# A change to a kernel

A Trainium2 kernel in raw Bass. Each change is traced through the code before it is run; then its result is given, and at the end why.

## The inputs

The reference program's inputs, by name, type and shape:

~~~text
L0_attn_x: float32 [4, 1024, 128]
L0_attn_W1: float32 [128, 256]
L0_attn_b1: float32 [256]
L0_attn_W2: float32 [128, 256]
L0_attn_b2: float32 [256]
L0_attn_conv_w: float32 [256, 4]
L0_attn_conv_b: float32 [256]
L0_attn_A_log: float32 [256, 16]
L0_attn_x_proj_w: float32 [256, 96]
L0_attn_dt_proj_w: float32 [64, 256]
L0_attn_dt_proj_b: float32 [256]
L0_attn_D_skip: float32 [256]
L0_attn_Wo: float32 [256, 128]
L0_attn_bo: float32 [128]
L0_ffn_router_w: float32 [8, 128]
L0_ffn_gate_w: float32 [8, 352, 128]
L0_ffn_up_w: float32 [8, 352, 128]
L0_ffn_down_w: float32 [8, 128, 352]
L0_c: float32 [4, 128]
L0_wmod: float32 [128, 768]
~~~

## The kernel

This version passes the check below. Parts that the changes do not touch are left out, as marked.

~~~python
from contextlib import ExitStack
import concourse.bass as bass
from concourse import mybir
fp32 = mybir.dt.float32
fp32r = mybir.dt.float32r
int32 = mybir.dt.int32
ALU = mybir.AluOpType
ACT = mybir.ActivationFunctionType
AX = mybir.AxisListType
ds = bass.ds
P = 128
BATCH, SEQ, HID = 4, 1024, 128
MLP, NSTATE, DTRANK, CONVK = 256, 16, 64, 4
EXPERTS, INTER, TOPK = 8, 352, 2
NTOK = BATCH * SEQ
HALVES = MLP // P
BANK = 512
CH = SEQ // P
SEG = SEQ // BANK
LN_EPS = 1e-5
PROJ = DTRANK + 2 * NSTATE
GAPS = 2 * NSTATE
RING, DA_SLOTS, C_SLOTS = 4, 4, 2
# ... lines 24 to 35 stand in the diff
def value(eng, count):
    return count if isinstance(count, int) else eng.snap(eng.to_reg(count))
def adaln_kernel(nc, xT_d, w1_d, w2_d, wo_d, xproj_d, dtw_d, alog_d, conv_d, cols_d, bo_d, router_d,
                 gate_d, up_d, down_d, cT_d, wmod_d, outT_d, xs_d, ys_d):
    ctx = ExitStack()
    with ctx:
        def sb(name, shape, dt=fp32):
            return ctx.enter_context(nc.sbuf_tensor(name, shape, dt))
        def sem(name):
            return ctx.enter_context(nc.semaphore(name))
        xT = sb("xT", [P, NTOK])
# ... lines 47 to 66 left out
        mod = sb("mod", [P, 6, BATCH])
        modt = sb("modt", [P, 2, BATCH])
# ... lines 69 to 77 stand in the diff
        h2r = sb("h2r", [P, CH, HID])
        PADW = SEQ + P
        ubm = sb("ubm", [P, HALVES * PADW])
        z = sb("z", [P, HALVES, SEQ])
        ROWW = HALVES * SEQ
# ... lines 83 to 85 left out
        gate = sb("gate", [P, 2, HALVES, SEQ])
# ... lines 87 to 99 left out
        chosen = sb("chosen", [P, TOPK, RW])
        both = sb("both", [P, RW])
        picked = sb("picked", [P, TOPK, RW])
        HEAD = CH // 2
# ... lines 104 to 120 stand in the diff
        yg = z
        o_sb = sq
        v_sb = z
        e_sb = ubm[:, 0:HALVES * SEQ].rearrange("p (a s) -> p a s", a=HALVES)
        w_sb = ysb[:, :, :].rearrange("p c m -> p (c m)").rearrange("p (a s) -> p a s", a=HALVES)
        lw_sb = xcsq
        wmod = ring[:, 0, 0, 0:6 * P].rearrange("p (k m) -> p k m", k=6)
# ... lines 128 to 134 stand in the diff
        xs, xsT, ob = tiles_of(odd, 0, XS_SLOTS), tiles_of(odd, 4 * P, 2), tiles_of(odd, 6 * P, XS_SLOTS)
        innerT = tiles_of(odd, 10 * P, 2, NIN * P)
        th, sg, inner = (tiles_of(ubm, 2 * k * INTER, 2, INTER) for k in range(3))
        mix = xc.rearrange("p (c h) -> p c h", h=HID)
# ... lines 139 to 143 left out
        PBC = [bank(4), bank(5)]
        PF = bank(6, 2)
        PX, PU, PI, PO, PM = bank(0)[:, 0:P], bank(3), bank(4), bank(5)[:, 0:P], bank(7)
# ... lines 147 to 155 left out
        zeroed = sem("zeroed")
        setup = sem("setup")
        siluc_ready, mod_filled, mod_step, a_exp = (sem(n) for n in ("siluc_ready", "mod_filled", "mod_step", "a_exp"))
# ... lines 159 to 164 left out
        pad_clear, conv_step = sem("pad_clear"), [sem(f"conv_step{a}") for a in range(HALVES)]
        tanhz_ready, u_ready = sem("tanhz_ready"), sem("u_ready")
        av_ready, e_ready, lw_ready, w_ready, lost_ready, softplus_step, delta_ready, du_ready = (
            sem(n) for n in ("av_ready", "e_ready", "lw_ready", "w_ready", "lost_ready", "softplus_step", "delta_ready",
                             "du_ready"))
        b_filled, dbu_ready, c_filled, c_copied, da_ready, scanned, prod_ready, dve_prod_ready, summed = (
# ... lines 171 to 190 stand in the diff
        def scattered_before(eng, b):
            if isinstance(b, int):
                wait(eng, table_written, writes(b))
            else:
                eng.wait_ge(prod_ready, (b + 1) * NSTATE + 1)
        def on_dve(b, n):
            return isinstance(b, int) and b == BATCH - 1 and n in DVE_PRODUCTS
        def wait_product(eng, b, n):
# ... lines 199 to 204 left out
            else:
                own = sum(on_dve(b, m) for m in range(n))
                eng.wait_ge(prod_ready, b * NSTATE + n + 1 - own)
        def each_gap(b, work):
            for gap in range(GAPS):
                work(gap, b)
        def rows(first, inside, last, eng):
            first(0)
# ... lines 213 to 241 stand in the diff
            sp.dma_start(wmod, wmod_d.rearrange("h (k m) -> h k m", k=6)).then_inc(loaded["c"], 16)
            sp.dma_start(bo[:, :], bo_d).then_inc(loaded["c"], 16)
            sp.dma_start(xT[:, 0:SEQ], xT_d[:, 0:SEQ]).then_inc(loaded_x[0], 16)
            sp.dma_start(w1[:, :], w1_d).then_inc(loaded["attn"], 16)
            sp.dma_start(w2[:, :], w2_d).then_inc(loaded["attn"], 16)
            sp.dma_start(wo[:, :, :], wo_d.rearrange("(a p) m -> p a m", p=P)).then_inc(loaded["attn"], 16)
            sp.dma_start(xproj[:, :, :], xproj_d.rearrange("(a p) m -> p a m", p=P)).then_inc(loaded["attn"], 16)
            sp.dma_start(dtw[:, :], dtw_d).then_inc(loaded["attn"], 16)
            sp.dma_start(A[:, :, :], alog_d.rearrange("(a p) m -> p a m", p=P)).then_inc(loaded["attn"], 16)
            sp.dma_start(conv[:, :, :], conv_d.rearrange("(a p) m -> p a m", p=P)).then_inc(loaded["attn"], 16)
            sp.dma_start(cols[:, :, :], cols_d.rearrange("p (k a) -> p k a", k=5)).then_inc(loaded["attn"], 16)
            sp.dma_start(router[:, :], router_d).then_inc(loaded["attn"], 16)
# ... lines 254 to 309 stand in the diff
                                    pattern=[[1, P]], channel_multiplier=-1).then_inc(setup, 1)
            nc.gpsimd.affine_select(out=before[:, :, :], in_=before[:, :, :], compare_op=ALU.is_gt, fill=0.0, base=0,
                                    pattern=[[1, EXPERTS], [-1, EXPERTS]], channel_multiplier=0).then_inc(setup, 1)
# ... lines 313 to 319 stand in the diff
                    c = gap - 23
                    for j in range(TOPK):
                        i = j * CH + c
                        table_ = xs_d[int(isinstance(b, int) and b == BATCH - 1)]
# ... lines 324 to 329 stand in the diff
                    step = b * NSTATE + n
                    if not on_dve(b, n):
                        pool.wait_ge(scanned, (step + 1) * HALVES)
                        pool.wait_ge(c_copied, (step + 1) * SEG)
                        nc.gpsimd.tensor_tensor(ring[:, n % RING], ring[:, n % RING],
                                                Csb[:, n % C_SLOTS, :].unsqueeze(1).to_broadcast([P, HALVES, SEQ]),
                                                ALU.mult).then_inc(prod_ready, 1)
                    for gap in (2 * n, 2 * n + 1):
                        if tail_b is not None:
                            tail(gap, tail_b)
# ... lines 340 to 354 stand in the diff
                return nc.tensor.matmul(out, lhsT, rhs, start=start, stop=stop)
            def turn(out, block_in, start=True):
                return nc.tensor.matmul(out, block_in, ident[0:block_in.shape[0], 0:block_in.shape[0]],
                                        is_transpose=True, start=start, stop=True, skip_group_check=True)
# ... lines 359 to 364 left out
            def mean(b, k):
                def work():
                    for g in range(SEG):
                        last = product(PF[:, g * BANK:(g + 1) * BANK], mean_w[:, :], xT[:, ds(b * SEQ + g * BANK, BANK)])
                    return last
                fill(f"mean{k}", b, work)
            def var(b, k):
                pe.wait_ge(sq_ready[k], b + 1)
                def work():
                    for c in range(CH):
                        last = product(PF[:, c:c + 1], sq[:, c * P:(c + 1) * P], mean_w[:, 0:1])
                    return last
                fill(f"var{k}", b, work)
            def rstd(b, k):
                pe.wait_ge(rstd_ready[k], b + 1)
                def work():
                    for c in range(CH):
                        last = turn(PF[:, c * P:(c + 1) * P], small[:, 5, c:c + 1].to_broadcast([P, P]))
# ... lines 383 to 518 left out
            for k in range(6):
                last = product(PBC[0][:, k * BATCH:(k + 1) * BATCH], wmod[:, k, :], siluc[:, :])
# ... lines 521 to 523 left out
            pe.wait_ge(mod_step, MOD_STEPS)
            each_gap(0, front)
            fill_b(0, 0)
            rows(lambda b: scan(b, None, b + 1), lambda b: scan(b, b - 1, b + 1), lambda b: scan(b, b - 1, None), pe)
            for n in (NSTATE - 2, NSTATE - 1):
# ... lines 529 to 535 stand in the diff
                if held in ahead_of:
                    return ahead_of.pop(held)
                return pe.value_load(expert[0:1, ds(k, 1)], min_val=0, max_val=EXPERTS - 1)
            def gate_up(k, par, e):
                pe.wait_ge(xt_read, k + 1)
                wait(pe, sg_ready, k - 1)
# ... lines 542 to 544 left out
            def turn_inner(k, par):
                pe.wait_ge(inner_ready, k + 1)
                wait(pe, it_read, k)
                for c, (i0, w) in enumerate(INNER):
                    last = turn(PI[0:w, c * P:(c + 1) * P], inner[:, par % 2, i0:i0 + w])
                last.then_inc(it_filled, 1)
            def down(k, par, e):
# ... lines 552 to 554 left out
                wait(pe, o_read, k)
                for c, (i0, w) in enumerate(INNER):
# ... lines 557 to 573 stand in the diff
                    e_down = expert_of(k - 3, "down")
                if not static or k + 1 < TILES:
                    slot = (par + 1) % XS_SLOTS
                    extra = 1 if par + 1 == XS_SLOTS else 0
                    pe.wait_ge(xs_loaded[slot], 16 * (rnd + extra + 1))
                    wait(pe, xt_read, k + 1)
                    turn(PX, xs[:, slot, :]).then_inc(xt_filled, 1)
                if not static or 0 <= k - 3 < TILES:
                    down(k - 3, par - 3, e_down)
                if not static or k < TILES:
                    gate_up(k, par, e_gate)
                if par % XS_SLOTS < XS_SLOTS - 1 or (static and k >= TILES - 1):
                    if not static or k + 1 < TILES:
                        ahead_of["gate"] = expert_of(k + 1, None)
                    if not static or 0 <= k - 2 < TILES:
                        ahead_of["down"] = expert_of(k - 2, None)
                if not static or 0 <= k - 1 < TILES:
# ... lines 591 to 597 stand in the diff
                act.wait_ge(read[f"mean{k}"], b + 1)
                nc.scalar.activation(sq, xc, ACT.Square).then_inc(sq_ready[k], 1)
# ... lines 600 to 604 left out
            def modulate(b, k):
                count = value(act, b + 1)
# ... lines 607 to 665 left out
            def tail(gap, b):
# ... lines 667 to 669 left out
                if gap == 9:
                    count = value(act, b + 1)
# ... lines 672 to 681 left out
                if gap == 18:
                    act.wait_ge(route, b * 12 + 2)
# ... lines 684 to 690 stand in the diff
                if front_b is not None:
                    front(gap, front_b)
                if tail_b is not None:
                    tail(gap, tail_b)
            def decays(b, n):
                for a in range(HALVES):
                    free = value(act, (b * NSTATE + n) * HALVES + a - DA_SLOTS + 1)
                    row = value(act, b + 1)
# ... lines 699 to 728 left out
            def tile(k, par, rnd):
                static = isinstance(k, int)
                if not static or k < TILES:
                    act.wait_ge(g_filled, k + 1)
                    wait(act, sg_ready, k - 1)
                    nc.scalar.activation(th[:, par % 2, :], PG(par)[:, 0:INTER], ACT.Tanh, scale=0.5
                                         ).then_inc(tanh_ready, 1)
                if not static or 0 <= k - 1 < TILES:
# ... lines 737 to 748 stand in the diff
            def center(b, k):
                dve.wait_ge(filled[f"mean{k}"], b + 1)
                V.tensor_tensor(xc, xT[:, ds(b * SEQ, SEQ)], PF, ALU.subtract).then_inc(read[f"mean{k}"], 1)
            def variance(b, k):
                dve.wait_ge(filled[f"var{k}"], b + 1)
                V.tensor_scalar(small[:, 0, :], PF[:, 0:CH], LN_EPS, None, ALU.add).then_inc(read[f"var{k}"], 1)
# ... lines 755 to 820 left out
            def tail(gap, b):
                step = [b * 12]
                def then(ins):
                    ins.then_inc(route, 1)
                    step[0] = step[0] + 1
                    dve.wait_ge(route, step[0])
# ... lines 827 to 849 left out
                if gap == 19:
# ... lines 851 to 855 left out
                    shape = [P, CH, EXPERTS, EXPERTS]
# ... lines 857 to 867 left out
                if gap == 21:
                    dve.wait_ge(route, b * 12 + 12)
                    V.scalar_tensor_tensor(picked[:, :, :], chosen[:, :, :], 0.5,
                                           prob[:, :].unsqueeze(1).to_broadcast([P, TOPK, RW]), ALU.mult, ALU.mult
                                           ).then_inc(wsum, 1)
                    dve.wait_ge(wsum, b + 1)
                    V.reduce_sum(wsel[:, ds(b, 1), :].rearrange("p b (j c) -> p (b j) c", c=CH),
# ... lines 875 to 882 stand in the diff
                    dve.wait_ge(place, s[0])
                dve.wait_ge(filled["prefix"], b + 1)
# ... lines 885 to 926 stand in the diff
                if tail_b is not None:
                    tail(gap, tail_b)
            def scan(b, tail_b, front_b):
                dve.wait_ge(du_ready, b + 1)
                for n in range(NSTATE):
                    step = b * NSTATE + n
                    wait(dve, summed, step - RING + 1)
                    for g in range(SEG):
                        cut = slice(g * BANK, (g + 1) * BANK)
# ... lines 936 to 945 left out
                    if on_dve(b, n):
                        dve.wait_ge(scanned, (step + 1) * HALVES)
                        dve.wait_ge(c_copied, (step + 1) * SEG)
                        V.tensor_tensor(ring[:, n % RING], ring[:, n % RING],
                                        Csb[:, n % C_SLOTS, :].unsqueeze(1).to_broadcast([P, HALVES, SEQ]), ALU.mult
                                        ).then_inc(dve_prod_ready, 1)
# ... lines 952 to 976 stand in the diff
            for a in range(HALVES):
                V.tensor_scalar(Ddiag[:, a, :], ident[:, :], cols[:, 4, a:a + 1], None, ALU.mult).then_inc(mod_step, 1)
            V.tensor_scalar(b2half[:, :], cols[:, 1, :], 0.5, None, ALU.mult).then_inc(mod_step, 1)
            dve.wait_ge(a_exp, 1)
            V.tensor_scalar(A[:, :, :], A[:, :, :], -1.0, None, ALU.mult).then_inc(mod_step, 1)
# ... lines 982 to 988 left out
            def tile(k, par, rnd):
                static = isinstance(k, int)
                if not static or k + 1 < TILES:
                    turned(k + 1, par + 1)
                if not static or 0 <= k - 3 < TILES:
                    slot = (par - 3) % XS_SLOTS
                    dve.wait_ge(o_filled, k - 2)
                    wait(dve, ys_stored[slot], 16 * (rnd + (-1 if par < 3 else 0)))
                    V.tensor_copy(ob[:, slot, :], PO).then_inc(o_read, 1)
                if not static or k < TILES:
                    dve.wait_ge(tanh_ready, k + 1)
                    wait(dve, inner_ready, k - 1)
                    V.scalar_tensor_tensor(sg[:, par % 2, :], th[:, par % 2, :], 1.0, PG(par)[:, 0:INTER], ALU.add, ALU.mult
                                           ).then_inc(sg_ready, 1)
                    dve.wait_ge(sg_ready, k + 1)
# ... lines 1004 to 1030 stand in the diff
    from concourse import mybir as mb
    from concourse.bass_utils import run_bass_kernel_spmd
    a = {k: np.asarray(v) for k, v in inputs.items()}
    at, ff = "L0_attn_", "L0_ffn_"
# ... lines 1035 to 1045 left out
    }
    arrays = {f"in_{k}": np.ascontiguousarray(v) for k, v in arrays.items()}
# ... lines 1048 to 1057 stand in the diff
~~~

## The check

Each version is built for the chip and then run in the instruction-level simulator with its race detector on. The run must end, and the outputs must be finite and agree with the reference within bounds. A version can fail by a data race, a semaphore race, a deadlock, NaN or inf, wrong values, a read of memory that it has not written, or a refusal by the build. The simulator fills memory that was never written with NaN and refuses most reads of bytes that still belong to an earlier tile. The race detector takes semaphore waits and drains, with what follows from them, as order. Queue order serves between TensorE's matmuls and transposes, except in the row-tile case below; on another engine it does not order a compute instruction's write after an earlier compute instruction's read, whatever the distance. It also counts as data races, when nothing orders them, two engines on one PSUM bank and 32-partition quadrant, reads included; two matmuls from different row tiles of one tiling mode into one bank and quadrant; and two Pool instructions in which different Q7 cores both read or both write the same 16 partitions, the cores being counted from each operand's start partition. A wait on an engine's compute instruction covers its earlier compute instructions. Most reads of SBUF or PSUM bytes last written under another tensor's name are refused, padding included.

## Change 1, to the kernel above

~~~diff
--- before.py
+++ after.py
@@ -24,12 +24,16 @@
 INNER = [(c * P, min(P, INTER - c * P)) for c in range(-(-INTER // P))]
 NIN = len(INNER)
 XS_SLOTS = 4
-ROW_TILES = -(-(TOPK * SEQ // P + EXPERTS - 1) // XS_SLOTS) * XS_SLOTS
-ROW_SLOTS = ROW_TILES * P
-TILES = BATCH * ROW_TILES
+SHARED = BATCH - 1
+def tiles_for(rows):
+    return -(-(rows * TOPK * SEQ // P + EXPERTS - 1) // XS_SLOTS) * XS_SLOTS
+SHARED_TILES, LAST_TILES = tiles_for(SHARED), tiles_for(1)
+TILES = SHARED_TILES + LAST_TILES
+REGION = SHARED * SEQ + P
+SPARE_TILES = SHARED_TILES - SHARED * TOPK * SEQ // P
+MIX_STEP = SHARED_TILES + 6
 TAIL_GAP = 4
 DVE_PRODUCTS = (6, 10, 13, 15)
-COMBINE_LAG = 20
 def wait(eng, signal, count):
     if not (isinstance(count, int) and count <= 0):
         eng.wait_ge(signal, count)
@@ -69,9 +73,12 @@
         gabo = sb("gabo", [P, BATCH])
         gahalf = sb("gahalf", [P, BATCH])
         before = sb("before", [P, EXPERTS, EXPERTS])
-        tile_i = sb("tile_i", [P, ROW_TILES], int32)
-        tile_f = sb("tile_f", [P, ROW_TILES])
-        rowbase = sb("rowbase", [P, 1])
+        tile_i = sb("tile_i", [P, SHARED_TILES], int32)
+        tile_f = sb("tile_f", [P, SHARED_TILES])
+        lane_i = sb("lane_i", [P, 1], int32)
+        lane_f = sb("lane_f", [P, 1])
+        region_f = sb("region_f", [P, EXPERTS])
+        zeros = sb("zeros", [P, HID])
         xcsq = sb("xcsq", [P, 2, SEQ])
         xc, sq = xcsq[:, 0, :], xcsq[:, 1, :]
         hT = sb("hT", [P, SEQ])
@@ -104,17 +111,23 @@
         sums = sb("sums", [P, 2, HEAD + CH, EXPERTS])
         ntile_i = sb("ntile_i", [P, EXPERTS], int32)
         ntile = sb("ntile", [P, EXPERTS])
+        firsts = sb("firsts", [P, EXPERTS])
         starts = sb("starts", [P, EXPERTS])
         ends = sb("ends", [P, EXPERTS])
         pairs8 = sb("pairs8", [P, EXPERTS, EXPERTS])
         slot_f = sb("slot_f", [P, RW])
         pos_f = sb("pos_f", [P, TOPK * CH])
         pos = sb("pos", [P, TOPK * CH], int32)
-        pos_all = sb("pos_all", [P, BATCH, TOPK * CH], int32)
-        pos_g = sb("pos_g", [P, TOPK * CH], int32)
+        pos_all = sb("pos_all", [P, SHARED * TOPK * CH])
+        pos_g = sb("pos_g", [P, BATCH * TOPK * CH], int32)
+        free = sb("free", [P, EXPERTS])
+        shift = sb("shift", [P, SHARED * TOPK * CH * EXPERTS])
+        moved = sb("moved", [P, SHARED * TOPK * CH])
+        pad = sb("pad", [P, EXPERTS], int32)
+        tile_row = sb("tile_row", [P, SHARED_TILES], int32)
         wsel = sb("wsel", [P, BATCH, TOPK * CH])
-        past = sb("past", [P, ROW_TILES * EXPERTS])
-        expert_f = sb("expert_f", [P, ROW_TILES])
+        past = sb("past", [P, SHARED_TILES * EXPERTS])
+        expert_f = sb("expert_f", [P, SHARED_TILES])
         expert = sb("expert", [P, TILES], int32)
         ubv = ubm[:, :].rearrange("p (a s) -> p a s", a=HALVES)
         ub, ubpad = ubv[:, :, P - CONVK + 1:], ubv[:, :, P - CONVK + 1:P]
@@ -128,7 +141,8 @@
         gate_w = stream[:, 0:EXPERTS * INTER]
         up_w = stream[:, EXPERTS * INTER:2 * EXPERTS * INTER]
         down_w = dA[:, :, :].rearrange("p r s -> p (r s)")[:, 0:NIN * EXPERTS * HID].rearrange("p (c m) -> p c m", c=NIN)
-        gath = gate[:, :, :, :].rearrange("p r a s -> p r (a s)").rearrange("p r (j h) -> p r j h", h=HID)
+        gath = gate[:, :, :, :].rearrange("p r a s -> p (r a s)").rearrange("p (q j h) -> p q j h", j=TOPK, h=HID)
+        GATH_SLOTS = 2 * ROWW // (TOPK * HID)
         def tiles_of(area, at, count, width=P):
             return area[:, at:at + count * width].rearrange("p (k h) -> p k h", k=count)
         odd = stream[:, 3 * ROWW:]
@@ -171,20 +185,21 @@
             sem(n) for n in ("b_filled", "dbu_ready", "c_filled", "c_copied", "da_ready", "scanned", "prod_ready", "dve_prod_ready",
                              "summed"))
         y_out, x1_ready = sem("y_out"), sem("x1_ready")
-        route, prob_exp, chosen_ready, pos_ready, table_written, table_cleared, rowstep, wsum, wsel_ready, place, table = (
-            sem(n) for n in ("route", "prob_exp", "chosen_ready", "pos_ready", "table_written", "table_cleared", "rowstep",
-                             "wsum", "wsel_ready", "place", "table"))
+        route, prob_exp, chosen_ready, pos_ready, pos_kept, table_written, table_cleared, rowstep, wsum, wsel_ready, place, table, group, padded = (
+            sem(n) for n in ("route", "prob_exp", "chosen_ready", "pos_ready", "pos_kept", "table_written", "table_cleared", "rowstep",
+                             "wsum", "wsel_ready", "place", "table", "group", "padded"))
         xs_loaded = [sem(f"xs_loaded{k}") for k in range(XS_SLOTS)]
         xt_filled, xt_read, g_filled, u_filled, tanh_ready, sg_ready, inner_ready, it_filled, it_read, o_filled, o_read = (
             sem(n) for n in ("xt_filled", "xt_read", "g_filled", "u_filled", "tanh_ready", "sg_ready", "inner_ready",
                              "it_filled", "it_read", "o_filled", "o_read"))
         ys_stored = [sem(f"ys_stored{k}") for k in range(XS_SLOTS)]
-        gathered = [sem(f"gathered{c}") for c in range(CH)]
-        pos_back, mixed, mt_filled, mt_read, stored = (
-            sem(n) for n in ("pos_back", "mixed", "mt_filled", "mt_read", "stored"))
+        gathered = [sem(f"gathered{k}") for k in range(GATH_SLOTS)]
+        mixed, mt_filled, mt_read, stored = (
+            sem(n) for n in ("mixed", "mt_filled", "mt_read", "stored"))
         ATTN_LOADS = 9
-        SETUP = 8
-        MOD_STEPS = 18
+        SETUP = 9
+        PAD_STEP, GROUP_STEPS = 1, 20
+        MOD_STEPS = 20
         block = ctx.enter_context(nc.Block())
         def writes(b):
             return 16 * b * TOPK * CH
@@ -213,29 +228,23 @@
             with eng.Fori(1, BATCH - 1) as b:
                 inside(b)
             last(BATCH - 1)
-        def tile_schedule(eng, tile, beside, opened, combine):
-            rounds = TILES // XS_SLOTS
-            at = -(-(GAPS - TAIL_GAP) // 2 // XS_SLOTS)
-            for t in range(at * XS_SLOTS):
+        def tile_schedule(eng, tile, beside, combine):
+            opening = -(-(GAPS - TAIL_GAP) // 2 // XS_SLOTS)
+            closing = MIX_STEP // XS_SLOTS
+            for t in range(opening * XS_SLOTS):
                 for gap in (TAIL_GAP + 2 * t, TAIL_GAP + 2 * t + 1):
                     if gap < GAPS:
                         beside(gap, BATCH - 1)
                 tile(t, t % XS_SLOTS, t // XS_SLOTS)
-            opened()
-            for b in range(BATCH - 1):
-                until = -(-((b + 1) * ROW_TILES + COMBINE_LAG) // XS_SLOTS)
-                with eng.Fori(at, until) as i:
-                    for k in range(XS_SLOTS):
-                        tile(i * XS_SLOTS + k, k, i)
-                combine(b)
-                at = until
-            if at < rounds - 1:
-                with eng.Fori(at, rounds - 1) as i:
-                    for k in range(XS_SLOTS):
-                        tile(i * XS_SLOTS + k, k, i)
-            for k in range(XS_SLOTS + 3):
-                tile((rounds - 1) * XS_SLOTS + k, k, rounds - 1)
-            combine(BATCH - 1)
+            with eng.Fori(opening, closing) as i:
+                for k in range(XS_SLOTS):
+                    tile(i * XS_SLOTS + k, k, i)
+            for t in range(closing * XS_SLOTS, MIX_STEP + BATCH * CH + 4):
+                if t < TILES + 3:
+                    rnd = min(t // XS_SLOTS, TILES // XS_SLOTS - 1)
+                    tile(t, t - rnd * XS_SLOTS, rnd)
+                if t >= MIX_STEP:
+                    combine(t - MIX_STEP)
         @block.sync
         def _(sp):
             sp.dma_start(cT[:, :], cT_d).then_inc(loaded["c"], 16)
@@ -254,56 +263,59 @@
             for b in range(1, BATCH):
                 sp.dma_start(xT[:, b * SEQ:(b + 1) * SEQ], xT_d[:, b * SEQ:(b + 1) * SEQ]).then_inc(loaded_x[b], 16)
             sp.wait_ge(zeroed, 1)
-            for b in range(BATCH):
-                table_, at = xs_d[b // (BATCH - 1)], b % (BATCH - 1) * ROW_SLOTS
-                sp.dma_start(table_[at:at + ROW_SLOTS, :].rearrange("(k p) h -> p k h", p=P),
-                             h2r[:, 0:1, :].to_broadcast([P, ROW_TILES, HID])).then_inc(table_cleared, 16)
+            for table_, first, n in ((xs_d[1], 0, LAST_TILES), (xs_d[0], EXPERTS * REGION, SPARE_TILES)):
+                sp.dma_start(table_[first:first + n * P, :].rearrange("(k p) h -> p k h", p=P),
+                             zeros[:, :].unsqueeze(1).to_broadcast([P, n, HID])).then_inc(table_cleared, 16)
             sp.wait_ge(summed, (BATCH - 1) * NSTATE + 1)
             sp.dma_start(gate_w, gate_d).then_inc(loaded["gateup"], 16)
             sp.dma_start(up_w, up_d).then_inc(loaded["gateup"], 16)
             sp.wait_ge(scanned, BATCH * NSTATE * HALVES)
-            sp.wait_ge(table_written, writes(BATCH - 1))
-            rounds, row_rounds = TILES // XS_SLOTS, ROW_TILES // XS_SLOTS
-            def load(i, k, last_row):
+            sp.wait_ge(table_written, writes(SHARED))
+            sp.wait_ge(padded, 16 * EXPERTS)
+            sp.wait_ge(group, GROUP_STEPS)
+            rounds, shared_rounds = TILES // XS_SLOTS, SHARED_TILES // XS_SLOTS
+            def load(i, k, shared):
+                t = i * XS_SLOTS + k
+                row = (sp.value_load(tile_row[0:1, ds(t, 1)], min_val=0, max_val=EXPERTS * REGION + (SPARE_TILES - 1) * P)
+                       if shared else (t - SHARED_TILES) * P)
                 if not isinstance(i, int) or i > 0:
-                    sp.wait_ge(xt_filled, i * XS_SLOTS + (k + 1 - XS_SLOTS))
-                first = (BATCH - 1) * ROW_TILES if last_row else 0
-                sp.dma_start(xs[:, k, :], xs_d[int(last_row)][ds((i * XS_SLOTS + k - first) * P, P), :]
-                             ).then_inc(xs_loaded[k], 16)
+                    sp.wait_ge(xt_filled, t + (1 - XS_SLOTS))
+                sp.dma_start(xs[:, k, :], xs_d[1 - shared][ds(row, P), :]).then_inc(xs_loaded[k], 16)
             for k in range(XS_SLOTS):
-                load(0, k, False)
+                load(0, k, True)
             for c, (i0, k) in enumerate(INNER):
                 sp.dma_start(down_w[0:k, c, :].rearrange("i (e h) -> i e h", e=EXPERTS),
                              down_d.rearrange("(e i) h -> i e h", e=EXPERTS)[i0:i0 + k, :, :]).then_inc(loaded["down"], 16)
-            def store(i, k, b):
-                sp.wait_ge(o_read, i * XS_SLOTS + (k + 1))
-                sp.dma_start(ys_d[b][ds((i * XS_SLOTS + k - b * ROW_TILES) * P, P), :], ob[:, k, :]
+            def store(i, k, shared):
+                t = i * XS_SLOTS + k
+                sp.wait_ge(o_read, t + 1)
+                sp.dma_start(ys_d[1 - shared][ds((t if shared else t - SHARED_TILES) * P, P), :], ob[:, k, :]
                              ).then_inc(ys_stored[k], 16)
             for k in range(XS_SLOTS):
-                load(1, k, False)
-            last_load = (BATCH - 1) * row_rounds - 2
-            cuts = sorted({b * row_rounds for b in range(BATCH)} | {last_load, rounds - 2})
+                load(1, k, True)
+            cuts = [0, shared_rounds - 2, shared_rounds, rounds - 2]
             for first, end in zip(cuts, cuts[1:]):
-                if first == last_load:
+                if first == shared_rounds - 2:
                     sp.wait_ge(table_written, writes(BATCH))
                 with sp.Fori(first, end) as i:
                     for k in range(XS_SLOTS):
-                        load(i + 2, k, first >= last_load)
-                        store(i, k, first // row_rounds)
+                        load(i + 2, k, first < shared_rounds - 2)
+                        store(i, k, first < shared_rounds)
             for i in (rounds - 2, rounds - 1):
                 for k in range(XS_SLOTS):
-                    store(i, k, BATCH - 1)
+                    store(i, k, False)
             for k in range(XS_SLOTS):
                 sp.wait_ge(ys_stored[k], 16 * (TILES // XS_SLOTS))
         @block.gpsimd
         def _(pool):
-            nc.gpsimd.memset(h2r[:, :, :], 0.0).then_inc(zeroed, 1)
+            nc.gpsimd.memset(zeros[:, :], 0.0).then_inc(zeroed, 1)
             nc.gpsimd.memset(ident[:, :], 0.0).then_inc(setup, 1)
             nc.gpsimd.memset(below[:, :], 1.0).then_inc(setup, 1)
             nc.gpsimd.memset(before[:, :, :], 1.0).then_inc(setup, 1)
             nc.gpsimd.memset(ones[:, :], 1.0).then_inc(setup, 1)
-            nc.gpsimd.iota(tile_i[:, :], pattern=[[1, ROW_TILES]], base=0, channel_multiplier=0).then_inc(setup, 1)
-            pool.wait_ge(setup, 5)
+            nc.gpsimd.iota(tile_i[:, :], pattern=[[1, SHARED_TILES]], base=0, channel_multiplier=0).then_inc(setup, 1)
+            nc.gpsimd.iota(lane_i[:, :], pattern=[[1, 1]], base=0, channel_multiplier=1).then_inc(setup, 1)
+            pool.wait_ge(setup, 6)
             nc.gpsimd.affine_select(out=ident[:, :], in_=ident[:, :], compare_op=ALU.not_equal, fill=1.0, base=0,
                                     pattern=[[-1, P]], channel_multiplier=1).then_inc(setup, 1)
             nc.gpsimd.affine_select(out=below[:, :], in_=below[:, :], compare_op=ALU.is_gt, fill=0.0, base=0,
@@ -313,7 +325,7 @@
             def tail(gap, b):
                 if gap == 23:
                     row = value(pool, b + 1)
-                    pool.wait_ge(table_cleared, 16 * BATCH)
+                    pool.wait_ge(table_cleared, 16 * 2)
                     pool.wait_ge(pos_ready, row)
                     pool.wait_ge(read["rows"], row)
                 if 23 <= gap < 23 + CH:
@@ -324,6 +336,11 @@
                         nc.gpsimd.indirect_dma_start(table_, bass.IndirectOffsetOnAxis(ap=pos[:, i:i + 1], axis=0),
                                                      h2r[:, c, :], None).then_inc(table_written, 16)
                 if gap == GAPS - 1:
+                    if isinstance(b, int) and b == SHARED - 1:
+                        pool.wait_ge(group, PAD_STEP)
+                        for e in range(EXPERTS):
+                            nc.gpsimd.indirect_dma_start(xs_d[0], bass.IndirectOffsetOnAxis(ap=pad[:, e:e + 1], axis=0),
+                                                         zeros[:, :], None).then_inc(padded, 16)
                     pool.wait_ge(table_written, writes(b + 1))
             def scan(b, tail_b):
                 for n in range(NSTATE):
@@ -340,15 +357,19 @@
             rows(lambda b: scan(b, None), lambda b: scan(b, b - 1), lambda b: scan(b, b - 1), pool)
             each_gap(BATCH - 1, tail)
             for b in range(BATCH):
-                pool.wait_ge(table_written, writes(BATCH))
-                for k in range(XS_SLOTS):
-                    pool.wait_ge(ys_stored[k], 16 * (ROW_TILES // XS_SLOTS) * (b + 1))
-                pool.wait_ge(pos_back, b + 1)
-                wait(pool, mixed, b * TOPK * CH)
-                for i in [j * CH + c for c in range(CH) for j in range(TOPK)]:
-                    nc.gpsimd.indirect_dma_start(gath[:, 0, i, :], None, ys_d[b],
-                                                 bass.IndirectOffsetOnAxis(ap=pos_g[:, i:i + 1], axis=0)
-                                                 ).then_inc(gathered[i % CH], 16)
+                shared = b < SHARED
+                if b in (0, SHARED):
+                    for k in range(XS_SLOTS):
+                        pool.wait_ge(ys_stored[k], 16 * ((SHARED_TILES if shared else TILES) // XS_SLOTS))
+                    pool.wait_ge(group, GROUP_STEPS)
+                    pool.wait_ge(rowstep, 1)
+                for c in range(CH):
+                    wait(pool, mixed, TOPK * (b * CH + c + 1 - GATH_SLOTS))
+                    for j in range(TOPK):
+                        i = (b * TOPK + j) * CH + c
+                        nc.gpsimd.indirect_dma_start(gath[:, (b * CH + c) % GATH_SLOTS, j, :], None, ys_d[1 - shared],
+                                                     bass.IndirectOffsetOnAxis(ap=pos_g[:, i:i + 1], axis=0)
+                                                     ).then_inc(gathered[(b * CH + c) % GATH_SLOTS], 16)
         @block.tensor
         def _(pe):
             def product(out, lhsT, rhs, start=True, stop=True):
@@ -529,7 +550,7 @@
                 add_state(BATCH - 1, n)
             before_fill[0] = (read["prefix"], READS["prefix"] * (BATCH - 1))
             pe.wait_ge(loaded["gateup"], 32)
-            pe.wait_ge(table, 4 * (BATCH - 1))
+            pe.wait_ge(group, GROUP_STEPS)
             pe.wait_ge(y_out, BATCH)
             ahead_of = {}
             def expert_of(k, held):
@@ -557,17 +578,19 @@
                     last = product(PO, innerT[0:w, par % 2, c * P:(c + 1) * P],
                                    down_w[0:w, c, ds(e * HID, HID)], c == 0, c == NIN - 1)
                 last.then_inc(o_filled, 1)
-            def combine(b):
-                if b == BATCH - 3:
-                    pe.wait_ge(table, 4 * BATCH)
-                for g in range(SEG):
-                    wait(pe, mt_read, b * SEG + g)
-                    pe.wait_ge(mixed, (b * SEG + g + 1) * (CH // SEG * TOPK))
+            def combine(m):
+                h, rest = divmod(m, CH // SEG)
+                if rest == 0 and 1 <= h <= BATCH * SEG:
+                    h -= 1
+                    wait(pe, mt_read, h)
+                    pe.wait_ge(mixed, (h + 1) * (CH // SEG * TOPK))
                     for c in range(CH // SEG):
-                        last = turn(PM[:, c * P:(c + 1) * P], mix[:, g * (CH // SEG) + c, :])
+                        last = turn(PM[:, c * P:(c + 1) * P], mix[:, h % SEG * (CH // SEG) + c, :])
                     last.then_inc(mt_filled, 1)
             def tile(k, par, rnd):
                 static = isinstance(k, int)
+                if static and k == MIX_STEP // XS_SLOTS * XS_SLOTS:
+                    pe.wait_ge(table, 3)
                 if not static or k < TILES:
                     e_gate = expert_of(k, "gate")
                 if not static or 0 <= k - 3 < TILES:
@@ -591,7 +614,7 @@
                     turn_inner(k - 1, par - 1)
             pe.wait_ge(xs_loaded[0], 16)
             turn(PX, xs[:, 0, :]).then_inc(xt_filled, 1)
-            tile_schedule(pe, tile, tail, lambda: None, combine)
+            tile_schedule(pe, tile, tail, combine)
         @block.scalar
         def _(act):
             def square(b, k):
@@ -684,7 +707,7 @@
                     nc.scalar.activation(prob[:, :], prob[:, :], ACT.Exp).then_inc(prob_exp, 1)
                 if gap == 19:
                     act.wait_ge(filled["rows"], b + 1)
-                    act.wait_ge(table_cleared, 16 * BATCH)
+                    act.wait_ge(table_cleared, 16 * 2)
                     scattered_before(act, b)
                     nc.scalar.copy(h2r[:, :, :].rearrange("p c h -> p (c h)"), PF).then_inc(read["rows"], 1)
             def gap_work(gap, tail_b, front_b):
@@ -737,12 +760,14 @@
                     act.wait_ge(it_filled, k)
                     wait(act, o_filled, k - 2)
                     nc.scalar.copy(innerT[:, (par - 1) % 2, :], PI[:, 0:NIN * P]).then_inc(it_read, 1)
-            def send(b):
-                act.wait_ge(mt_read, (b + 1) * SEG)
-                act.dma_start(outT_d[:, b * SEQ:(b + 1) * SEQ], xT[:, b * SEQ:(b + 1) * SEQ]).then_inc(stored, 16)
-            tile_schedule(act, tile, tail, lambda: None, lambda b: send(b - 1) if b else None)
-            send(BATCH - 1)
-            act.wait_ge(stored, 16 * BATCH)
+            def combine(m):
+                h, rest = divmod(m - 3, CH // SEG)
+                if rest == 0 and 1 <= h <= BATCH * SEG:
+                    act.wait_ge(mt_read, h)
+                    cut = slice((h - 1) * BANK, h * BANK)
+                    act.dma_start(outT_d[:, cut], xT[:, cut]).then_inc(stored, 16)
+            tile_schedule(act, tile, tail, combine)
+            act.wait_ge(stored, 16 * BATCH * SEG)
         @block.vector
         def _(dve):
             V = nc.vector
@@ -875,8 +900,17 @@
                                  picked[:, :, :].rearrange("p j (c e) -> p j c e", e=EXPERTS), AX.X).then_inc(wsel_ready, 1)
                 if gap == 23:
                     positions(b)
+            def tile_places(total, then):
+                then(V.tensor_scalar(ntile_i[:, :], total, float(P - 1), None, ALU.add))
+                then(V.tensor_scalar(ntile_i[:, :], ntile_i[:, :], P.bit_length() - 1, None, ALU.arith_shift_right))
+                then(V.tensor_copy(ntile[:, :], ntile_i[:, :]))
+                then(V.tensor_tensor(pairs8[:, :, :], before[:, :, :],
+                                     ntile[:, :].unsqueeze(1).to_broadcast([P, EXPERTS, EXPERTS]), ALU.mult))
+                then(V.reduce_sum(firsts[:, :], pairs8[:, :, :], AX.X))
+                then(V.tensor_tensor(ends[:, :], firsts[:, :], ntile[:, :], ALU.add))
             def positions(b):
-                s = [b * 14]
+                last = isinstance(b, int) and b == BATCH - 1
+                s = [b * 8]
                 def then(ins):
                     ins.then_inc(place, 1)
                     s[0] = s[0] + 1
@@ -885,42 +919,70 @@
                 V.tensor_copy(by_expert(slot_f[:, :]), by_expert(PF[:, 0:RW])).then_inc(read["prefix"], 1)
                 V.tensor_copy(sums[:, 0, HEAD:, :], by_expert(PF[:, BANK:BANK + RW])).then_inc(read["prefix"], 1)
                 dve.wait_ge(read["prefix"], 2 * (b + 1))
-                for i, shift in enumerate((1, 2, 4)):
+                for i, shift_ in enumerate((1, 2, 4)):
                     then(V.tensor_tensor(sums[:, (i + 1) % 2, HEAD:, :], sums[:, i % 2, HEAD:, :],
-                                         sums[:, i % 2, HEAD - shift:HEAD - shift + CH, :], ALU.add))
+                                         sums[:, i % 2, HEAD - shift_:HEAD - shift_ + CH, :], ALU.add))
                 total = sums[:, 1, HEAD + CH - 1, :]
-                then(V.tensor_scalar(ntile_i[:, :], total, float(P - 1), None, ALU.add))
-                then(V.tensor_scalar(ntile_i[:, :], ntile_i[:, :], 7, None, ALU.arith_shift_right))
-                then(V.tensor_copy(ntile[:, :], ntile_i[:, :]))
-                then(V.tensor_tensor(pairs8[:, :, :], before[:, :, :],
-                                     ntile[:, :].unsqueeze(1).to_broadcast([P, EXPERTS, EXPERTS]), ALU.mult))
-                then(V.reduce_sum(starts[:, :], pairs8[:, :, :], AX.X))
-                then(V.tensor_tensor(ends[:, :], starts[:, :], ntile[:, :], ALU.add))
-                then(V.tensor_scalar(starts[:, :], starts[:, :], float(P), rowbase[:, 0:1], ALU.mult, ALU.add))
+                if last:
+                    tile_places(total, then)
+                    then(V.tensor_scalar(starts[:, :], firsts[:, :], float(P), None, ALU.mult))
                 then(V.tensor_tensor(by_expert(slot_f[:, :]), by_expert(slot_f[:, :]),
                                      sums[:, 1, HEAD - 1:HEAD - 1 + CH, :], ALU.add))
                 then(V.tensor_tensor(by_expert(slot_f[:, :]), by_expert(slot_f[:, :]),
                                      starts[:, :].unsqueeze(1).to_broadcast([P, CH, EXPERTS]), ALU.add))
+                if not last:
+                    then(V.tensor_tensor(starts[:, :], starts[:, :], total, ALU.add))
                 then(V.tensor_tensor(picked[:, :, :], chosen[:, :, :],
                                      slot_f[:, :].unsqueeze(1).to_broadcast([P, TOPK, RW]), ALU.mult))
                 then(V.reduce_sum(pos_f[:, :].rearrange("p (j c) -> p j c", j=TOPK),
                                   picked[:, :, :].rearrange("p j (c e) -> p j c e", e=EXPERTS), AX.X))
                 scattered_before(dve, b)
                 V.tensor_copy(pos[:, :], pos_f[:, :]).then_inc(pos_ready, 1)
-                V.tensor_copy(pos_all[:, ds(b, 1), :].squeeze(1), pos_f[:, :]).then_inc(rowstep, 1)
-                shape = [P, ROW_TILES, EXPERTS]
-                pt = past[:, :].rearrange("p (k e) -> p k e", e=EXPERTS)
-                V.tensor_tensor(pt, tile_f[:, :].unsqueeze(2).to_broadcast(shape),
-                                ends[:, :].unsqueeze(1).to_broadcast(shape), ALU.is_ge).then_inc(table, 1)
-                dve.wait_ge(table, b * 4 + 1)
-                V.reduce_sum(expert_f[:, :], pt, AX.X).then_inc(table, 1)
-                if isinstance(b, int) and b == BATCH - 2:
-                    V.memset(rowbase[:, :], 0.0).then_inc(table, 1)
+                if last:
+                    V.tensor_copy(pos_g[:, SHARED * TOPK * CH:], pos_f[:, :]).then_inc(rowstep, 1)
+                    experts_of(SHARED_TILES, LAST_TILES, table, 0)
                 else:
-                    V.tensor_scalar(rowbase[:, :], rowbase[:, :], float(ROW_SLOTS), None, ALU.add).then_inc(table, 1)
-                dve.wait_ge(table, b * 4 + 3)
-                V.tensor_scalar(expert[:, ds(b * ROW_TILES, ROW_TILES)], expert_f[:, :], float(EXPERTS - 1), None, ALU.min
-                                ).then_inc(table, 1)
+                    V.tensor_copy(pos_all[:, ds(b * (TOPK * CH), TOPK * CH)], pos_f[:, :]).then_inc(pos_kept, 1)
+                if isinstance(b, int) and b == SHARED - 1:
+                    shared_table()
+            def experts_of(first, n, signal, count):
+                shape = [P, n, EXPERTS]
+                pt = past[:, 0:n * EXPERTS].rearrange("p (k e) -> p k e", e=EXPERTS)
+                V.tensor_tensor(pt, tile_f[:, 0:n].unsqueeze(2).to_broadcast(shape),
+                                ends[:, :].unsqueeze(1).to_broadcast(shape), ALU.is_ge).then_inc(signal, 1)
+                dve.wait_ge(signal, count + 1)
+                V.reduce_sum(expert_f[:, 0:n], pt, AX.X).then_inc(signal, 1)
+                dve.wait_ge(signal, count + 2)
+                V.tensor_scalar(expert[:, first:first + n], expert_f[:, 0:n], float(EXPERTS - 1), None, ALU.min
+                                ).then_inc(signal, 1)
+                return pt
+            def shared_table():
+                s = [0]
+                def then(ins):
+                    ins.then_inc(group, 1)
+                    s[0] += 1
+                    dve.wait_ge(group, s[0])
+                then(V.tensor_scalar(pad[:, :], starts[:, :], lane_f[:, 0:1], None, ALU.add))
+                then(V.tensor_tensor(free[:, :], starts[:, :], region_f[:, :], ALU.subtract))
+                tile_places(free[:, :], then)
+                then(V.tensor_scalar(free[:, :], ntile[:, :], float(-P), float(REGION), ALU.mult, ALU.add))
+                pt = experts_of(0, SHARED_TILES, group, s[0])
+                s[0] += 3
+                dve.wait_ge(group, s[0])
+                then(V.tensor_tensor(pt, pt, free[:, :].unsqueeze(1).to_broadcast([P, SHARED_TILES, EXPERTS]), ALU.mult))
+                then(V.reduce_sum(expert_f[:, :], pt, AX.X))
+                then(V.scalar_tensor_tensor(tile_row[:, :], tile_f[:, :], float(P), expert_f[:, :], ALU.mult, ALU.add))
+                n = SHARED * TOPK * CH
+                shape = [P, n, EXPERTS]
+                sh = shift[:, :].rearrange("p (k e) -> p k e", e=EXPERTS)
+                dve.wait_ge(pos_kept, SHARED)
+                then(V.tensor_scalar(moved[:, :], pos_all[:, :], float(-REGION), None, ALU.add))
+                then(V.tensor_tensor(sh, moved[:, :].unsqueeze(2).to_broadcast(shape),
+                                     region_f[:, :].unsqueeze(1).to_broadcast(shape), ALU.is_ge))
+                then(V.tensor_tensor(sh, sh, free[:, :].unsqueeze(1).to_broadcast(shape), ALU.mult))
+                then(V.reduce_sum(moved[:, :], sh, AX.X))
+                then(V.tensor_tensor(pos_g[:, 0:n], pos_all[:, :], moved[:, :], ALU.subtract))
+                assert s[0] == GROUP_STEPS, s
             def gap_work(gap, tail_b, front_b):
                 if front_b is not None:
                     front(gap, front_b)
@@ -952,25 +1014,27 @@
                     gap_work(2 * n + 1, tail_b, front_b)
             V.memset(mean_w[:, :], 1.0 / HID).then_inc(mod_step, 1)
             V.memset(sums[:, :, :, :], 0.0).then_inc(mod_step, 1)
-            V.memset(rowbase[:, :], 0.0).then_inc(mod_step, 1)
             V.memset(half[:, :], 0.5).then_inc(mod_step, 1)
             dve.wait_ge(setup, SETUP)
             V.tensor_tensor(pick[:, :], ident[0:4 * NSTATE, 0:2 * NSTATE], ident[0:4 * NSTATE, 2 * NSTATE:4 * NSTATE],
                             ALU.add).then_inc(mod_step, 1)
             V.tensor_copy(tile_f[:, :], tile_i[:, :]).then_inc(mod_step, 1)
+            V.tensor_copy(lane_f[:, :], lane_i[:, :]).then_inc(mod_step, 1)
+            V.tensor_scalar(region_f[:, :], tile_i[:, 0:EXPERTS], float(REGION), None, ALU.mult).then_inc(mod_step, 1)
+            V.tensor_scalar(starts[:, :], tile_i[:, 0:EXPERTS], float(REGION), None, ALU.mult).then_inc(mod_step, 1)
             dve.wait_ge(mod_filled, 1)
             V.tensor_copy(mod[:, :, :], PBC[0][:, 0:6 * BATCH].rearrange("p (k b) -> p k b", k=6)).then_inc(mod_step, 1)
-            dve.wait_ge(mod_step, 7)
+            dve.wait_ge(mod_step, 9)
             gates = mod[:, 2:6:3, :]
             V.tensor_scalar(modt[:, :, :], gates, -1.0, 0.25, ALU.mult, ALU.max).then_inc(mod_step, 1)
-            dve.wait_ge(mod_step, 8)
+            dve.wait_ge(mod_step, 10)
             V.tensor_tensor(modt[:, :, :], modt[:, :, :], gates, ALU.max).then_inc(mod_step, 1)
             V.tensor_scalar(mod[:, 1:5:3, :], mod[:, 1:5:3, :], 1.0, None, ALU.add).then_inc(mod_step, 1)
-            dve.wait_ge(mod_step, 10)
+            dve.wait_ge(mod_step, 12)
             V.tensor_scalar(gates, gates, 0.0, 2.0, ALU.is_ge, ALU.mult).then_inc(mod_step, 1)
-            dve.wait_ge(mod_step, 11)
+            dve.wait_ge(mod_step, 13)
             V.scalar_tensor_tensor(gates, gates, -1.0, modt[:, :, :], ALU.add, ALU.mult).then_inc(mod_step, 1)
-            dve.wait_ge(mod_step, 12)
+            dve.wait_ge(mod_step, 14)
             V.tensor_scalar(gabo[:, :], mod[:, 2, :], bo[:, 0:1], None, ALU.mult).then_inc(mod_step, 1)
             V.tensor_scalar(gahalf[:, :], mod[:, 2, :], 0.5, None, ALU.mult).then_inc(mod_step, 1)
             dve.wait_ge(loaded["attn"], 16 * ATTN_LOADS)
@@ -1004,27 +1068,25 @@
                     dve.wait_ge(u_filled, k + 1)
                     wait(dve, it_filled, k - 1)
                     V.tensor_tensor(inner[:, par % 2, :], sg[:, par % 2, :], PU[:, 0:INTER], ALU.mult).then_inc(inner_ready, 1)
-            def combine(b):
-                wait(dve, mt_filled, b * SEG)
-                m0 = b * TOPK * CH
-                for c in range(CH):
-                    dve.wait_ge(gathered[c], 16 * TOPK * (b + 1))
-                    V.tensor_scalar(mix[:, c, :], gath[:, 0, c, :], wsel[:, ds(b, 1), c:c + 1].squeeze(1), None, ALU.mult
+            def combine(m):
+                b, c = divmod(m, CH)
+                if b < BATCH:
+                    wait(dve, mt_filled, (m - CH) // (CH // SEG) + 1)
+                    dve.wait_ge(gathered[m % GATH_SLOTS], 16 * TOPK * (m // GATH_SLOTS + 1))
+                    V.tensor_scalar(mix[:, c, :], gath[:, m % GATH_SLOTS, 0, :], wsel[:, b, c:c + 1], None, ALU.mult
                                     ).then_inc(mixed, 1)
-                    dve.wait_ge(mixed, m0 + 2 * c + 1)
-                    V.scalar_tensor_tensor(mix[:, c, :], gath[:, 0, CH + c, :], wsel[:, ds(b, 1), CH + c:CH + c + 1].squeeze(1),
+                    dve.wait_ge(mixed, 2 * m + 1)
+                    V.scalar_tensor_tensor(mix[:, c, :], gath[:, m % GATH_SLOTS, 1, :], wsel[:, b, CH + c:CH + c + 1],
                                            mix[:, c, :], ALU.mult, ALU.add).then_inc(mixed, 1)
-                for g in range(SEG):
-                    cut = ds(b * SEQ + g * BANK, BANK)
-                    dve.wait_ge(mt_filled, b * SEG + g + 1)
-                    V.scalar_tensor_tensor(xT[:, cut], PM, mod[:, 5, ds(b, 1)], xT[:, cut], ALU.mult, ALU.add
+                h, rest = divmod(m - 1, CH // SEG)
+                if rest == 0 and 1 <= h <= BATCH * SEG:
+                    h -= 1
+                    cut = slice(h * BANK, (h + 1) * BANK)
+                    dve.wait_ge(mt_filled, h + 1)
+                    V.scalar_tensor_tensor(xT[:, cut], PM, mod[:, 5, h // SEG:h // SEG + 1], xT[:, cut], ALU.mult, ALU.add
                                            ).then_inc(mt_read, 1)
-                if b + 1 < BATCH:
-                    V.tensor_scalar(pos_g[:, :], pos_all[:, b + 1, :], float(-((b + 1) % (BATCH - 1)) * ROW_SLOTS), None, ALU.add
-                                    ).then_inc(pos_back, 1)
             turned(0, 0)
-            tile_schedule(dve, tile, tail, lambda: V.tensor_copy(pos_g[:, :], pos_all[:, 0, :]).then_inc(pos_back, 1),
-                          combine)
+            tile_schedule(dve, tile, tail, combine)
 def kernel(**inputs):
     import numpy as np
     import concourse.bacc as bacc
@@ -1048,10 +1110,10 @@
     nc = bacc.Bacc("TRN2", target_bir_lowering=False, num_devices=1)
     args = [nc.dram_tensor(k, v.shape, mb.dt.from_np(v.dtype), kind="ExternalInput").ap() for k, v in arrays.items()]
     out = nc.dram_tensor("out_T", (HID, NTOK), mb.dt.float32, kind="ExternalOutput").ap()
-    token_tables = [nc.dram_tensor(f"token_table{k}", (n * ROW_SLOTS, HID), mb.dt.float32, kind="Internal").ap()
-                    for k, n in enumerate((BATCH - 1, 1))]
-    result_tables = [nc.dram_tensor(f"result_table{b}", (ROW_SLOTS, HID), mb.dt.float32, kind="Internal").ap()
-                     for b in range(BATCH)]
+    token_tables, result_tables = (
+        [nc.dram_tensor(f"{name}{k}", (n, HID), mb.dt.float32, kind="Internal").ap() for k, n in enumerate(sizes)]
+        for name, sizes in (("token_table", (EXPERTS * REGION + SPARE_TILES * P, LAST_TILES * P)),
+                            ("result_table", (SHARED_TILES * P, LAST_TILES * P))))
     adaln_kernel(nc, *args, out, token_tables, result_tables)
     r = run_bass_kernel_spmd(nc, [arrays], core_ids=[0])
     return np.ascontiguousarray(np.asarray(r.results[0]["out_T"]).T).reshape(BATCH, SEQ, HID)
~~~

### Trace

1. The diff in order.
- Constants: `ROW_TILES` = 24 and 96 tiles become `SHARED_TILES` = 56, `LAST_TILES` = 24, `TILES` = 80, `REGION` = 3200, `SPARE_TILES` = 8, `MIX_STEP` = 62.
- Tensors: `rowbase` goes. `lane_i/f`, `region_f`, `zeros`, `firsts`, `free`, `shift`, `moved`, `pad` and `tile_row` arrive. `pos_all` becomes fp32, and `pos_g` has 64 columns.
- `gath` covers all of `gate`. `GATH_SLOTS` = 2*2048/256 = 16.
- Semaphores: `pos_kept`, `group`, `padded` and 16 `gathered` arrive; `pos_back` goes. `SETUP` is 9, `MOD_STEPS` 20.
- `tile_schedule` calls `combine` once per step.
- SP: clears, loads by `tile_row`, stores. Pool: pad scatters, gathers. PE, ACT, DVE: finer `combine`. DVE: `positions`, `shared_table`.
- Host: two token tables and two result tables.

2. Setup counts. Pool performs four memsets with `setup`, two iotas (6, the count it waits for) and three `affine_select`: 9 = `SETUP`. On DVE, `mean_w`, `sums`, `half`, `pick`, `tile_f`, `lane_f`, `region_f`, `starts` give 8, and `mod` gives 9, the next wait. Then `modt` 10, 11, `mod` 12, `gates` 13, 14, `gabo` and `gahalf` 16, `Ddiag` 18, `b2half` 19, `A` 20. Counts and waits agree.

3. Positions. For batches 0 to 2 the `place` steps are three shifts, two slot adds, the `starts` update, `picked` and the reduce: 8, matching `b * 8`. The last batch starts at 24 and chains 14 of its own. `starts[e]` begins at e*3200 and grows by each total. An expert takes at most 1024 rows per batch, so at most 3072 + 128 pad rows = 3200: a region cannot spill. Every value stays below 26624, exact in fp32.

4. Does `shared_table` run, and exactly once? `last(BATCH - 1)` is static, so `tail_b` is the int 2 in gap 23; loop trips carry non-int indices below 2. Its steps: pad 1, free 2, `tile_places` 8, free 9, `experts_of` 12, product 13, reduce 14, `tile_row` 15, moved 16, sh 17, 18, reduce 19, `pos_g` 20. The assert holds. Each reader follows a wait on its producer; `experts_of(0, SHARED_TILES, group, s[0])` waits 10 and 11 inside, and 12 follows.

5. The arithmetic. `free[e]` = 3200 - 128*ntile[e]. For tile k of expert E, `tile_row` = 128k + sum over e<E of free = 3200E + 128(k - firsts[E]), the right row. A tile past all ends maps to 25600 + 128(k - used), with used at least 48, so at most 25600 + 896. That equals `max_val`, and adding 128 gives the table's 26624 rows. For `pos_g`, `moved` >= e*REGION means pos >= (e+1)*REGION, so the same sum is subtracted, leaving 128*firsts[E] plus the offset. Loads, stores and gathers use one numbering.

6. Are unwritten DRAM rows read? A final partial tile reads at most 127 rows past the count. `pad` = starts + lane covers 128 rows there, written from `zeros` before `sp.wait_ge(padded, 16 * EXPERTS)`. The spare rows 25600 to 26623 are cleared, as is all of table 1, and Pool waits for `table_cleared` 32 before scattering. Token rows and pad rows are disjoint, so their unordered scatters do not overlap. `zeros` is Pool's first memset; the wait on `setup` 6 covers it for Pool, and `zeroed` for SP.

7. Pool at gap 31 waits for `group` 1. DVE reaches that in gap 23, before needing Pool's n = 15 work, so no cycle arises. `table_written` 768 is awaited there before batch 3 scatters, so SP's `writes(SHARED)` cannot be met by a later batch.

8. SP rounds. `cuts` = [0, 12, 14, 18]. The first loop loads rounds 2..13 from the shared table. At 12 it waits for `writes(4)` and loads 14, 15 from table 1 while storing shared 12, 13. Then it loads 16..19 and stores 14..17; rounds 18 and 19 close. `xt_filled` t-3 means the slot's previous tile t-4 was turned. Batch 3's scatters depend on tail gaps interleaved with tiles 0..13, far ahead.

9. PE waits for `table` 3 only at k = 60, yet tiles 56..59 in the loop read `expert[56..59]`. Is that a race? `experts_of` for batch 3 sits in DVE gap 23, beside t = 9. By tile 55 `gate_up` has done `wait(pe, sg_ready, k - 1)`, with 54 there, hence DVE tile 53. That wait covers DVE's earlier instructions, `experts_of` included. The late wait leaves no gap.

10. The schedule: opening is 4 rounds (t = 0..15), the loop runs t = 16..59, static steps run t = 60..97, and tiles stop after 82. At t = 80..82, rnd = 19 and par = 4, 5, 6, so the DVE output slots are 1, 2, 3 as required. `combine` takes m = 0..35.

11. Combine by hand. DVE m = 0..3 brings `mixed` to 8; PE at m = 4 waits for 8 and fills bank 7 (512 fp32); DVE at m = 5 reads it after `mt_filled` 1; ACT at m = 7 sends after `mt_read` 1. Middle: DVE m = 8 overwrites mix column 0 after `mt_filled` (0//4)+1 = 1, when PE has read it. Last: PE m = 32, DVE m = 33, ACT m = 35 serve h = 8, giving eight sends and `stored` 128. PE's second fill waits for `mt_read` 1.

12. Gathers. m = 16 reuses slot 0 after `mixed` 2, meaning both reads at m = 0 finished; m = 31 waits for 32. `gathered[0]` counts 32, then 64, with DVE's wait between the two uses. Batch 3 waits for `ys_stored` 320, which needs tile 79's output at DVE t = 82 (m = 20); those mixes use gathers up to 20, already issued. No cycle. At b = 0, 224 per slot needs tile 55's output, at t = 58. Stores of one slot are serialised by DVE's `ys_stored` wait before refilling `ob`, so the count is unambiguous.

13. Does the now-used second half of `gate` still have attention readers? The gathers follow `ys_stored`, hence `o_read`, hence DVE, PE and ACT tile work queued after attention. `gath` is a view of `gate` itself, so the name agrees.

14. Legality. `pad`, `tile_row` and `pos_g` are int32 outputs from fp32 SBUF operands, and pointer scalars are [P,1] fp32. The Trainium skill's VectorE page says integer operands are converted and exact below 2^24. Growth is a few KiB of small tiles; the SBUF total cannot be formed because lines are left out.

15. Forecast: no fault found. The riskiest new access is SP's load at `ds(row, P)`, closed by `sp.wait_ge(padded, 16 * EXPERTS)` with `sp.wait_ge(group, GROUP_STEPS)`. Remaining doubt lies in space and register use out of view.

Verdict before the run: it passes the check (chance of passing: 77 in 100).

### Result

The version passed the check.

## Why change 1 passed

A near version failed with a semaphore race:

~~~text
SemaphoreRace: DVE (I-9069) waits for semaphore $221 gathered0 >= 32, which can be met by Pool (I-980) (incremented it to 16), Pool (I-983) (incremented it to 32) and also by Pool (I-1028) (incremented it to 48), Pool (I-1031) (incremented it to 64): on hardware the wait may pass after either.
~~~

From that version to this one:

~~~diff
--- before.py
+++ after.py
@@ -194,5 +194,5 @@
                              "it_filled", "it_read", "o_filled", "o_read"))
         ys_stored = [sem(f"ys_stored{k}") for k in range(XS_SLOTS)]
-        gathered = [sem(f"gathered{c}") for c in range(CH)]
+        gathered = [sem(f"gathered{k}") for k in range(GATH_SLOTS)]
         mixed, mt_filled, mt_read, stored = (
             sem(n) for n in ("mixed", "mt_filled", "mt_read", "stored"))
@@ -370,5 +370,5 @@
                         nc.gpsimd.indirect_dma_start(gath[:, (b * CH + c) % GATH_SLOTS, j, :], None, ys_d[1 - shared],
                                                      bass.IndirectOffsetOnAxis(ap=pos_g[:, i:i + 1], axis=0)
-                                                     ).then_inc(gathered[c], 16)
+                                                     ).then_inc(gathered[(b * CH + c) % GATH_SLOTS], 16)
         @block.tensor
         def _(pe):
@@ -1073,5 +1073,5 @@
                 if b < BATCH:
                     wait(dve, mt_filled, (m - CH) // (CH // SEG) + 1)
-                    dve.wait_ge(gathered[c], 16 * TOPK * (b + 1))
+                    dve.wait_ge(gathered[m % GATH_SLOTS], 16 * TOPK * (m // GATH_SLOTS + 1))
                     V.tensor_scalar(mix[:, c, :], gath[:, m % GATH_SLOTS, 0, :], wsel[:, b, c:c + 1], None, ALU.mult
                                     ).then_inc(mixed, 1)
~~~

The easiest break is in the gather pipeline. Sixteen `gath` slots let Pool run up to 16 combine steps ahead of DVE, because in batches 0 to 2, once it is past the waits at `b` = 0, its only brake is `wait(pool, mixed, TOPK * (b * CH + c + 1 - GATH_SLOTS))`.

In the near version the semaphores number eight: steps m = 0 and m = 8 both increment `gathered[0]`. The `mixed` wait at m = 8 has the count 2 * (9 - 16) = -14 and is skipped, so Pool's increments to 48 and 64 are not ordered after DVE's wait for 32. The message names exactly that: 16 and 32 by one pair, 48 and 64 by the next. DMA completions from a later gather could fill the count; the Trainium skill's DMA page warns of two DMAs in flight sharing one semaphore and calls for one per in-flight slot.

In this version `gathered[(b * CH + c) % GATH_SLOTS]` gives each slot its own semaphore. `gathered[0]` is next used at m = 16, where Pool waits for `mixed` 2. DVE raises that only after it has passed `gathered[0]` >= 32 and read both halves of the slot. The second wait, at m = 16, is for 64. The rule that decides is the checker's, shown in the message: a wait must not be reachable by an increment that it did not count and that is ordered neither after the wait nor after the increments the wait counted.

The trace in hindsight. Step 12 decided it: "m = 16 reuses slot 0 after `mixed` 2" and "`gathered[0]` counts 32, then 64, with DVE's wait between the two uses". That is the ordering whose absence the near run reports. Among the steps that leaned on unprinted lines are step 13, for the attention readers of `gate`, and step 14, which could form no SBUF total. The build and the run settle space for this version. The pass also settles the `tile_row` loads and the late `table` wait for the simulator only; no chip run is shown.

To carry over. When a change deepens a ring of DMA destinations, check that the completion semaphores are as many as the slots now in flight, and that the wait which frees a slot also follows the consumer's wait on that slot's semaphore, or the increments which that wait counted.
